# A change to a kernel

A Trainium2 kernel in raw Bass. Each change is traced through the code before it is run; then its result is given, and at the end why.

## The inputs

The reference program's inputs, by name, type and shape:

~~~text
x: float32 [32, 64, 1024]
itok_B_0_15: int32 [32]
itok_B_3_7: int32 [32]
L0_cond_weights: float32 [16, 64, 64]
L0_ffn_weight: float32 [1024, 1024]
L0_ffn_lora_A: float32 [8, 1024, 16]
L0_ffn_lora_B: float32 [8, 16, 1024]
L0_ffn_gw1: float32 [32, 1024]
L0_ffn_gb1: float32 [32]
L0_ffn_ln_gamma: float32 [32]
L0_ffn_ln_beta: float32 [32]
L0_ffn_gw2: float32 [8, 32]
L0_ffn_gb2: float32 [8]
L1_cond_weight: float32 [8, 1024, 1024]
L1_ffn_w_gate: float32 [2752, 1024]
L1_ffn_w_up: float32 [2752, 1024]
L1_ffn_w_down: float32 [1024, 2752]
~~~

## The kernel

This version passes the check below. Parts that the changes do not touch are left out, as marked.

~~~python
from contextlib import ExitStack
import concourse.bass as bass
from concourse import mybir
F32 = mybir.dt.float32
F16 = mybir.dt.float16
I8 = mybir.dt.int8
I32 = mybir.dt.int32
U8 = mybir.dt.uint8
I16 = mybir.dt.int16
ALU = mybir.AluOpType
ACT = mybir.ActivationFunctionType
X = mybir.AxisListType.X
ds = bass.ds
P = 128
NB, SEQ, D = 32, 64, 1024
NTOK = NB * SEQ
NT = NTOK // P
KC = D // P
H = D // 2
E, R, GH = 8, 16, 32
ER = E * R
CAPACITY = 3 * NTOK // E
NADP = 8
NSLOT = (NB + NADP) // 2
INNER = 2752
IC = (INNER + P - 1) // P
LAST = INNER - (IC - 1) * P
GRP = 512
HALF = GRP // 2
NP = IC // 2
NG = NTOK // GRP
TPG = GRP // P
READ_DUMMY, WRITE_DUMMY, SECOND_DUMMY = NB, NB + 2, NB + 3
ACT_COLS = (NB + 4) * SEQ
ACT_SCALE = 2.0 ** 4
WGT_SCALE = 2.0 ** 10
PROD = ACT_SCALE * WGT_SCALE
INTER_SCALE = 2.0 ** 4
ROUND = 1.5 * 2.0 ** 23 + 15360.0
BITS = 15360.0
LN_EPS = 1e-5
Q_EPS = 1e-5
NPIECE_G = 16
PIECE_G = INNER * D // P // NPIECE_G
NPIECE = 24
PIECE = -(-2 * INNER * D // P // NPIECE)
F_PERM, F_COND, F_READ, F_WRITE, F_SECOND, F_RANK, F_ADP, F_CUM, F_USED = 0, 32, 64, 84, 104, 124, 144, 152, 160
NFIELD = 161
NXR = 6
NX1 = 3
NSG = 3
NSD = 6
QT = NT // 4
MIXES = {0: (0, 1), 1: (2,), 2: (3,), 3: (4,), 4: (5,), 5: (6, 7), 6: (8,), 7: (9,), 8: (10,), 9: (11, 12), 10: (13,),
         11: (14,), 12: (15,)}
GATES = {1: (0, 1), 2: (2,), 3: (3,), 4: (4,), 5: (5, 6), 6: (7,), 7: (8,), 8: (9,), 9: (10, 11), 10: (12,), 11: (13,),
         12: (14,), 13: (15,)}
QUARTER_AT = {4: 0, 7: 1, 10: 2, 13: 3}
SUMS_AT = {**{m: (m - 1,) for m in range(1, 11)}, 11: (10, 11, 12), 12: (13, 14, 15)}
LAST_TURN = 12
CHUNK_AT = 9
PIECES_AT = {0: range(4, 8), 1: range(8, 10), 3: range(10, 16), 6: range(16, 22), 9: range(22, 24)}
TURNS = {**{k: (k + 1,) for k in range(4)}, 4: (5, 6), 5: (7,), 6: (8,), 7: (9,), 8: (10, 11), 9: (12,), 10: (13,),
         11: (14,), 12: (15,)}
LORAS = {**{k: (k + 2,) for k in range(3)}, 3: (5, 6), 4: (7,), 5: (8,), 6: (9,), 7: (10, 11), 8: (12,), 9: (13,),
         10: (14,), 11: (15,), 12: ()}
GATE_STEPS = ((1, 0, 0, True), (3, 3, 2, True), (4, 4, 1, True), (5, 5, 3, True),
              (2, 1, 0, False), (6, 2, 2, False), (0, 6, 3, False))
STEPS = ((1, 0, 0, True), (3, 3, 2, True), (4, 4, 1, True), (5, 5, 3, True),
         (0, 1, 0, False), (6, 2, 2, False), (2, 6, 3, False))
def build_program(nc, x, adapter_id, cond_id, cond_w, w0, lora_a, lora_b, gw1, gb1, ln_g, ln_b, gw2, gb2,
                  w1, w_gate, w_up, w_down, out):
    ctx = ExitStack()
    with ctx:
        def sb(name, shape, dt):
            return ctx.enter_context(nc.sbuf_tensor(name, shape, dt))
        def sem(name):
            return ctx.enter_context(nc.semaphore(name))
        w1s_dram = nc.dram_tensor("w1s_scratch", [NADP, KC, P, 2 * D], F16, kind="Internal").ap()
        x1_dram = nc.dram_tensor("x1_scratch", [NTOK, D], F32, kind="Internal").ap()
        wa_dram = nc.dram_tensor("wa_scratch", [NP, P, 2, 7 * H], F16, kind="Internal").ap()
        wb_dram = nc.dram_tensor("wb_scratch", [7, P, NP, H], F16, kind="Internal").ap()
# ... lines 83 to 114 left out
        def x1p(t):
            return act_f[:, :, t * SEQ:(t + 1) * SEQ]
        def rows_of(a):
            return a.rearrange("p (k c) -> p k c", k=2 * KC)
# ... lines 119 to 176 left out
        pair = [ctx.enter_context(nc.psum_tensor(f"pair{i}", [P, D], F32)) for i in range(4)]
        def q_bank(ic, kind):
            return bank16((6, 7, 6 if isinstance(ic, int) and ic < 3 else 4)[kind])
        def gate_bank(n, s):
            return pair[1][:, H:D] if isinstance(n, int) and n == 0 else pair[0][:, s * H:(s + 1) * H]
        def mix_pair(t):
            return pair[1 if t == 1 else 0]
        ix_ps = pair[0]
        def bank16(i):
            return pair[i // 2][:, (i % 2) * H:(i % 2 + 1) * H].bitcast(F16)
# ... lines 187 to 251 left out
        q_turned = [sem(f"q_turned{i}") for i in range(3)]
        q_out = [sem(f"q_out{i}") for i in range(3)]
        wa_step = sem("wa_step")
        wa_ready = sem("wa_ready")
# ... lines 256 to 258 left out
        wb_stored = sem("wb_stored")
# ... lines 260 to 294 left out
        def loop(eng, start, end):
            return nc.Fori(start, end, engines=bass.OrderedEngineSet([eng.engine]), hint_back_edge=True)
        def wait_if(eng, sem, n):
            if not isinstance(n, int) or n > 0:
                eng.wait_ge(sem, n)
        def at(a, i):
            if isinstance(i, int):
                return a[:, i]
            names = "bcd"[:len(a.shape) - 2]
            return a[:, ds(i, 1)].rearrange(f"p x {' '.join(names)} -> p (x {names[0]}) {' '.join(names[1:])}")
        def chunked(a):
            return a.rearrange("p (k c) -> p k c", k=KC)
        def field(eng, at, i, hi, least=0):
            return eng.value_load(ixi[0:1, ds(at + i, 1)], min_val=least, max_val=hi)
        wd_view = w_down.rearrange("(t p) i -> p t i", p=P)
        def load_q(eng, p, h, n, last=False, kinds=range(3)):
            rows, cols = ((IC - 1) * P, LAST) if last else ((p + h * NP) * P, P)
            for kind in kinds:
                if not isinstance(p, int) or n >= 2:
                    eng.wait_ge(q_turned[kind], n - 1)
# ... lines 315 to 322 left out
        def piece_cols(p):
            return p // 2 * PIECE, min(PIECE, INNER * D // P - p // 2 * PIECE)
        def piece_slot(p):
            return p if p < 4 else (p - 4) % NSD
        def load_piece(eng, p):
            at_p, n = piece_cols(p)
            s = piece_slot(p)
            if 4 <= p < 8 or p >= 10:
                eng.wait_ge((up_summed, down_summed)[p % 2], (p - (4 if p < 8 else NSD)) // 2 + 1)
            eng.dma_start(stat_in[s][:, 0:n], (up_flat, down_flat)[p % 2][:, at_p:at_p + n]).then_inc(piece_loaded[s], 16)
        def piece_count(p):
            s = piece_slot(p)
            return 16 * len([o for o in range(p + 1) if piece_slot(o) == s])
        def store_wa(eng, p, h, n):
            eng.wait_ge(wa_ready, n + 1)
            eng.dma_start(wa_dram[ds(p, 1), :, h].rearrange("a p n -> (a p) n"),
                          wa[h][:, 1:8, :].rearrange("p a b -> p (a b)")).then_inc(wa_stored[h], 16)
        def store_wb(eng, p):
            eng.wait_ge(wb_ready, p + 1)
            eng.dma_start(wb_dram[:, :, ds(p, 1), :].rearrange("o p a d -> p o (a d)"), wd[:, 0:7, :])\
               .then_inc(wb_stored, 16)
        def bank(s, i):
            return pair[2 * s + i // 2][:, (i % 2) * H:(i % 2 + 1) * H]
        W0_PAIR = (3, 1, 0, 2)
        FIRST = 5
        INDEX_ALL = 7
        FIRST_OPTIONAL = NSLOT - 3
        def stores(r):
            return 32 * (r + 1)
        def x1_stores(i):
            return 16 * len(range(i, NT, NX1))
# ... lines 354 to 356 left out
            def load_x(t):
                slot = t % NXR
                wait_if(sp, acc_released, t - NXR + 1)
                b0 = field(sp, F_PERM, 2 * t, NB - 1)
                b1 = field(sp, F_PERM, 2 * t + 1, NB - 1)
                sp.dma_start(x_nat[slot][0:SEQ, :], x_rows[ds(b0 * SEQ, SEQ), :]).then_inc(x_loaded[slot], 16)
                sp.dma_start(x_nat[slot][SEQ:P, :], x_rows[ds(b1 * SEQ, SEQ), :]).then_inc(x_loaded[slot], 16)
            def load_w(row_i, j):
                for q in range(4):
                    if j == 0:
                        sp.wait_ge(w0_transposed, q + 1)
                    else:
                        sp.wait_ge(w_low, 4 * j + q - 3)
                    sp.dma_start(w_nat[q], w1_rows[ds(row_i + (4 * (j % 2) + q) * P, P), :]).then_inc(w_loaded[q], 16)
            def load_sum(p):
                s = p % NSG
                if p < NSG:
                    sp.wait_ge(ag_high, 3)
                    sp.wait_ge(ag_low, 3)
                wait_if(sp, gate_summed, p - NSG + 1)
                sp.dma_start(stat_gate[s], gate_flat[:, p * PIECE_G:(p + 1) * PIECE_G]).then_inc(gate_loaded[s], 16)
# ... lines 378 to 407 left out
            def load_rank(r):
                for s in range(2):
                    sp.dma_start_transpose(w1_t[:, (r + 1) % 2, s],
                                           w1s_dram[r].rearrange("o p n -> (o p) n")[:, s * D:(s + 1) * D])\
                      .then_inc(w1_loaded, 16)
# ... lines 413 to 455 left out
            def load_products(q, o):
                wait_if(sp, step_done, q - 1)
                if q % 18 == 1:
                    sp.dma_start(ring_b[0][:, 0:FIRST], wb_dram[o][:, 0:FIRST]).then_inc(half_loaded, 16)
                    sp.dma_start(ring_b[0][:, FIRST:NP], wb_dram[o][:, FIRST:NP]).then_inc(step_loaded[0], 16)
                    return
                sp.dma_start(ring_b[(q + 1) % 2], wb_dram[o]).then_inc(step_loaded[(q + 1) % 2], 16)
            def load_unit(q, u, s):
                sp.wait_ge(step_done, q - 1)
                sp.dma_start(ring[s], wa_dram[ds(u, 1)].rearrange("a p h n -> (a p) (h n)"))\
                  .then_inc(step_loaded[s], 16)
            def load_res(g):
                for tt in range(TPG):
                    if tt == 0:
                        sp.wait_ge(inter_low, NP * (g + 1))
                    wait_if(sp, out_stored[tt], 32 * g)
                    sp.dma_start(res[tt], x1_dram[(TPG * g + tt) * P:(TPG * g + tt + 1) * P, :])\
                      .then_inc(res_loaded[tt], 16)
            def store_out(g, tt, done, n):
                m = TPG * g + tt
                b0 = field(sp, F_PERM, 2 * m, NB - 1)
                b1 = field(sp, F_PERM, 2 * m + 1, NB - 1)
                sp.wait_ge(done, n)
                sp.dma_start(out_rows[ds(b0 * SEQ, SEQ), :], res[tt][0:SEQ, :]).then_inc(out_stored[tt], 16)
                sp.dma_start(out_rows[ds(b1 * SEQ, SEQ), :], res[tt][SEQ:P, :]).then_inc(out_stored[tt], 16)
# ... lines 481 to 527 left out
            def load_cond(t, slot):
                c0 = field(pool, F_COND, 2 * t, 15)
                c1 = field(pool, F_COND, 2 * t + 1, 15)
                wait_if(pool, cond_loaded[slot], 8 * (t - slot))
                pool.dma_start(at(cond_bd[0:SEQ], t)[:, 0:SEQ], cond_rows[ds(c0 * SEQ, SEQ), :])\
                    .then_inc(cond_loaded[slot], 16)
                pool.dma_start(at(cond_bd[SEQ:P], t)[:, SEQ:P], cond_rows[ds(c1 * SEQ, SEQ), :])\
                    .then_inc(cond_loaded[slot], 16)
# ... lines 536 to 543 left out
            def low_inter(g, u, s):
                pool.wait_ge(inter_high, g * NP + u + 1)
                pool.tensor_tensor(at(iop[:, 1], u), st[s][:, 0:7], at(iop[:, 0], u), ALU.subtract)\
                    .then_inc(inter_low, 1)
# ... lines 548 to 553 left out
        def _(pe):
            def transpose8(dst, src, idn):
                for k in range(KC):
                    mm = pe.transpose(dst[:, k * P:(k + 1) * P], src[:, k * P:(k + 1) * P], idn[:, :])
                return mm
            def ix_sum(dst, lhs, rhs):
                return pe.matmul(dst, lhs, rhs, start=True, stop=True)
            def prep_w0(r):
                if r == 2:
                    pe.wait_ge(index_ready, INDEX_ALL)
                if r == 3:
                    pe.wait_ge(ag_low, 1)
                pe.wait_ge(w0_loaded[r], 16)
                wait_if(pe, w0_low, r - 3)
                transpose8(pair[W0_PAIR[r % 4]], w0_nat[r], ident).then_inc(w0_transposed, 1)
            pe.wait_ge(consts_ready, 3)
            pe.wait_ge(index_sorted, 1)
            ix_sum(ix_ps[0:1, 0:NB], ix_part, ix_onehot)
            ix_sum(ix_ps[0:1, NB:2 * NB], ix_cnd, ix_onehot)
            ix_sum(ix_ps[0:NB, 64:96], ix_adp_b, ix_onehot)
            ix_sum(ix_ps[0:NB, 96:97], ix_onehot, ix_adp).then_inc(index_sum, 1)
            pe.wait_ge(consts_ready, 7)
            prep_w0(0)
            pe.wait_ge(index_sorted, 2)
            ix_sum(ix_ps[0:NB, 97:98], ix_lt, ix_start)
            ix_sum(ix_ps[0:NB, 98:99], ix_le, ix_new)
            ix_sum(ix_ps[0:NB, 99:100], ix_shift, ix_adps1)
            ix_sum(ix_ps[0:NB, 100:101], ones[0:NB, 0:NB], ix_new).then_inc(index_sum, 1)
            prep_w0(1)
            pe.wait_ge(index_sorted, 3)
            for f, v_ in ((F_READ, ix_v[0]), (F_WRITE, ix_v[1]), (F_SECOND, ix_v[2]), (F_RANK, ix_v[3])):
                ix_sum(ix_ps[0:1, 128 + f:128 + f + NSLOT], v_, ix_pair)
            ix_sum(ix_ps[0:1, 128 + F_ADP:128 + F_ADP + NADP], ix_adps, ix_run)
            ix_sum(ix_ps[0:1, 128 + F_CUM:128 + F_CUM + NADP], ones[0:NB, 0:1], ix_upto).then_inc(index_sum, 1)
            pe.wait_ge(gw1_loaded, 16)
            for k in range(KC):
                mm = pe.transpose(pair[2][:, k * GH:(k + 1) * GH], gw1_nat[0:GH, k * P:(k + 1) * P],
                                  ident[0:GH, 0:GH])
            mm.then_inc(gw1_transposed, 1)
            for r in range(2, KC):
                prep_w0(r)
            def mix(t):
                slot = t % NXR
                pe.wait_ge(x_loaded[slot], 32 * (t // NXR + 1))
                pe.wait_ge(cond_loaded[t % 4], 32 * (t // 4 + 1))
                if t == 0:
                    pe.wait_ge(w0_low, KC - 1)
                if t > 1:
                    pe.wait_ge(y_low, t)
                for k in range(KC):
                    mm = pe.matmul(mix_pair(t)[:, k * P:(k + 1) * P], x_nat[slot][:, k * P:(k + 1) * P],
                                   at(cond_bd, t), start=True, stop=True)
                mm.then_inc(y_done, 1)
            def gate(t):
                s = t % 2
                if t == 0:
                    pe.wait_ge(ag_low, 3)
                pe.wait_ge(y_low, max(t + 1, 2))
                wait_if(pe, tmp_copied, t - 1)
                dst = pair[1][:, s * H:s * H + ER + GH]
                n = 0
                for k in range(KC):
                    for a, b in ((0, 0), (0, 1), (1, 0)):
                        mm = pe.matmul(dst, act_t[:, a, k, t * P:(t + 1) * P], ag[:, b, k, :],
                                       start=(n == 0), stop=(n == 3 * KC - 1))
                        n += 1
                mm.then_inc(tmp_done, 1)
            def main(t, quarters=range(4)):
                acc = pair[2 + t % 2]
                for q in quarters:
                    if q == 0:
                        pe.wait_ge(y_low, t + 1)
                        wait_if(pe, acc_released, t - 1)
                        if t < 2:
                            pe.wait_ge(w0_low, KC)
                    for k in (2 * q, 2 * q + 1):
                        for a, b in ((0, 0), (0, 1), (1, 0)):
                            for h in range(2):
                                mm = pe.matmul(acc[:, h * H:(h + 1) * H], act_t[:, a, k, t * P:(t + 1) * P],
                                               w0_t[:, 4 * h:4 * h + 4, b, k, :],
                                               start=(k == 0 and a + b == 0), stop=(k == KC - 1 and a == 1))
                    if q == 3:
                        mm.then_inc(main_done, 1)
            def lora_pair(t):
                return pair[t if t < 2 else 3]
            def lora(t):
                if t == 0:
                    pe.wait_ge(tmpw_low, 2)
                elif t == 2:
                    pe.wait_ge(acc_released, NT)
                elif t > 2:
                    pe.wait_ge(x1_ready, t)
                for a, b in ((0, 0), (0, 1), (1, 0)):
                    for h in range(2):
                        mm = pe.matmul(lora_pair(t)[:, h * H:(h + 1) * H], tmpw_t[:, a, t * P:(t + 1) * P],
                                       lb[:, b, h * H:(h + 1) * H], start=(a + b == 0), stop=(a == 1))
                mm.then_inc(lora_done, 1)
            def turn_x1(t):
                pe.wait_ge(x1_ready, t + 1)
                if t == 0:
                    pe.wait_ge(acc_released, NT - 1)
                else:
                    pe.wait_ge(x1_low, t)
                transpose8(pair[2], x1_nat[t % NX1], ident).then_inc(x1_transposed, 1)
            for m in range(NT - 1):
                mixes, gates = MIXES.get(m, ()), GATES.get(m, ())
                for t in mixes[:1]:
                    mix(t)
                for t in gates[:1]:
                    gate(t)
                for t in mixes[1:]:
                    mix(t)
                for t in gates[1:]:
                    gate(t)
                main(m)
                if m == NT - 3:
                    pe.wait_ge(count_ready, 1)
                    pe.wait_ge(tmp_copied, NT)
                    pe.matmul(pair[1][:, 0:2 * E], ones[:, :], cnt[:, :, :].rearrange("p a b -> p (a b)"),
                              start=True, stop=True).then_inc(totals_done, 1)
            pe.wait_ge(tmpw_ready, 1)
            pe.wait_ge(y_low, NT)
            for t in range(NT):
                mm = pe.transpose(pair[t // 8][:, (t % 8) * P:(t % 8 + 1) * P], tmp[:, t, 0:ER], ident[:, :])
                if t % 8 == 7:
                    mm.then_inc(tmpw_transposed, 1)
            main(NT - 1, (0, 1, 2))
            lora(0)
            main(NT - 1, (3,))
            turn_x1(0)
            lora(1)
            def linear(k, s, turn_at={}, lora_at={}):
                rank = field(pe, F_RANK, k, NADP - 1)
                at = field(pe, F_READ, k, NB * SEQ)
                if k == 0:
                    pe.wait_ge(acc_released, NT)
                if k < 2:
                    pe.wait_ge(x1_ready, k + 1)
                pe.wait_ge(x1_low, min(k + 1, NT))
                pe.wait_ge(w1_loaded, rank * 32 + 32)
                wait_if(pe, z_copied_a, k - 1)
                wait_if(pe, z_copied_v, k - 1)
                buf = (rank + 1) % 2
                n = 0
                for c in range(KC):
                    if c in turn_at:
                        wait_if(pe, z_low, k - 1)
                        turn_x1(turn_at[c])
                    if c in lora_at:
                        lora(lora_at[c])
                    for a, b in ((0, 0), (0, 1), (1, 0)):
                        for h in range(2):
                            mm = pe.matmul(pair[s][:, h * H:(h + 1) * H], act_t[:, a, c, ds(at, P)],
                                           w1_t[:, ds(buf, 1), b, c, h * H:(h + 1) * H].rearrange("p x o -> p (x o)"),
                                           start=(n == 0), stop=(n == 3 * KC - 1))
                        n += 1
                mm.then_inc(z_done, 1)
            def linear_t(k, s):
                pe.wait_ge(z_copied_a, k + 1)
                pe.wait_ge(z_copied_v, k + 1)
                pe.wait_ge(x1_low, max(TURNS[min(k + 1, LAST_TURN)]) + 1)
                wait_if(pe, z_low, k)
                transpose8(pair[2], z_nat[s], ident).then_inc(z_transposed, 1)
            pe.wait_ge(consts_ready, 9)
            for k in range(LAST_TURN + 1):
                turns, loras = TURNS[k], LORAS[k]
                linear(k, k % 2, {4: turns[0]} if len(turns) == 1 else {3: turns[0], 6: turns[1]},
                       {6: loras[0]} if len(loras) == 2 else {})
                if loras:
                    lora(loras[-1])
                if k > 0:
                    linear_t(k - 1, (k - 1) % 2)
            def halves(a):
                return a.bitcast(F16).rearrange("p (k c two) -> p k c two", k=KC, two=2)[:, :, :, 0]
            def turn_q(n, h, p, kinds=(2, 0, 1)):
                for kind in kinds:
                    pe.wait_ge(*((rounded[kind], n + 1) if kind else ((rounded[0], rounded_odd)[h], p + 1)))
                    if isinstance(n, int) and n < 3 and kind == 2:
                        pe.wait_ge(q_out[0], n + 1)
                    elif isinstance(n, int) and 0 < n <= 3 and kind == 0:
                        pe.wait_ge(q_out[2], n)
                    elif not isinstance(n, int) or n > 0:
                        pe.wait_ge(q_out[kind], n)
                    src = halves((wq_gate[h], wq_up[h], wq_down[h])[kind])
                    dst = q_bank(n, kind)
                    for k in range(KC):
                        mm = pe.transpose(dst[:, k * P:(k + 1) * P], src[:, k], ident16[:, :])
                    mm.then_inc(q_turned[kind], 1)
            def gate_up(n, s):
                pe.wait_ge(q_out[0], n + 1)
                pe.wait_ge(q_out[1], n + 1)
                wait_if(pe, prod_done, n - 1)
                if isinstance(n, int) and n == 0:
                    pe.wait_ge(z_copied_a, FIRST_OPTIONAL - 1)
                    pe.wait_ge(z_copied_v, FIRST_OPTIONAL - 1)
                if isinstance(n, int) and n == 1:
                    pe.wait_ge(gate_scaled, 1)
                for dst, first in ((gate_bank(n, s), 2), (pair[1][:, s * H:(s + 1) * H], 0)):
                    for k in range(KC):
                        for a in range(2):
                            mm = pe.matmul(dst,
                                           wa[s][:, first + k // 4, (k % 4) * P:(k % 4 + 1) * P],
                                           act_t[:, a, k, 0:GRP],
                                           start=(k == 0 and a == 0), stop=(k == KC - 1 and a == 1))
                mm.then_inc(gu_done, 1)
            k = FIRST_OPTIONAL
            pe.wait_ge(stat_summed, 3)
            pe.wait_ge(x1_ready, NT)
            pe.matmul(pair[3][:, 0:3], ones[:, :], ssum[:, 0:3], start=True, stop=True).then_inc(totals_done, 1)
            linear(k - 4, 1)
            linear_t(k - 5, 0)
            turn_q(0, 0, 0, (0, 1))
            linear(k - 3, 0)
            turn_q(0, 0, 0, (2,))
            linear_t(k - 4, 1)
            linear(k - 2, 1)
            turn_q(1, 1, 0, (0, 1))
            linear_t(k - 3, 0)
            linear(k - 1, 0)
            turn_q(1, 1, 0, (2,))
            linear_t(k - 2, 1)
            turn_q(2, 0, 1, (0, 1))
            pe.wait_ge(z_low, GRP // SEQ)
            gate_up(0, 0)
            linear_t(k - 1, 0)
            gate_up(1, 1)
            pe.wait_ge(z_low, k)
            pairs = field(pe, F_CUM, NADP - 1, NSLOT)
            with pe.If(pairs > k):
                pe.wait_ge(prod_done, 2)
                linear(k, (k) % 2)
                linear_t(k, (k) % 2)
                pe.wait_ge(z_low, k + 1)
                with pe.If(pairs > k + 1):
                    linear(k + 1, (k + 1) % 2)
                    linear_t(k + 1, (k + 1) % 2)
                    pe.wait_ge(z_low, k + 1 + 1)
                    with pe.If(pairs > k + 2):
                        linear(k + 2, (k + 2) % 2)
                        linear_t(k + 2, (k + 2) % 2)
                        pe.wait_ge(z_low, k + 2 + 1)
            def token_op(g, o, k):
                if o < 3:
                    at_g, quarter = g, (0, 2, 3)[o]
                else:
                    at_g, quarter = g - 1, o - 3
                c = at_g * GRP + quarter % 2 * HALF
                return [act_t[:, a, quarter // 2 * 4 + k, c:c + HALF] for a in range(2)]
            def unit(g, i, s):
                base = NP * (g - 1) + 2 * i + s
                s_bank = (s + g) % 2
                pe.wait_ge(step_loaded[s], 16 * i + 16 * (9 * g - 5 + s))
                if isinstance(i, int) and i == 0:
                    pe.wait_ge(t_low, 4 * g)
                    pe.wait_ge(out21_done, 2 * g - 1 + s)
                else:
                    pe.wait_ge(inter1_done, base - 1)
                for j in range(7):
                    o_a, o_b, b, opens = GATE_STEPS[j]
                    if j == 4:
                        pe.wait_ge(p1_copied, base + 1)
                    if j == 5:
                        pe.wait_ge(c22_step, 2 * base + 1)
                    if j == 6:
                        pe.wait_ge(c22_step, 2 * base + 2)
                    for h in (1, 0):
                        for k in range(KC // 2):
                            moving = token_op(g, o_b, k)
                            for a in range(2):
                                mm = pe.matmul(bank(s_bank, b)[:, (1 - h) * HALF:(2 - h) * HALF],
                                               ring_a[s][:, h, o_a, k], moving[a],
                                               start=(opens and h == 1 and k == 0 and a == 0),
                                               stop=((not opens or b == 1) and h == 0 and k == KC // 2 - 1
                                                     and a == 1),
                                               skip_group_check=True)
                    mm.then_inc(gs_done if j < 6 else step_done, 1)
            def down(g):
                for j in range(7):
                    o_a, o_b, b, opens = STEPS[j]
                    q = 18 * g + j
                    r = (q + 1) % 2
                    if j == 1:
                        pe.wait_ge(half_loaded, 16 * (g + 1))
                    else:
                        pe.wait_ge(step_loaded[r], 16 * (q // 2 + 1))
                    cut = (NP - 1, FIRST, NP)[min(j, 2)]
                    for part in (range(0, cut), range(cut, NP))[:2 if cut < NP else 1]:
                        if j == 1 and part[0] > 0:
                            pe.wait_ge(step_loaded[r], 16 * (q // 2 + 1))
                        for tp in range(2):
                            s_bank = (NP + g + tp) % 2
                            if j == 0 and part[0] == 0 and tp == 0:
                                pe.wait_ge(inter_low, NP * g + NP - 1)
                                if g == 0:
                                    for kind in range(3):
                                        pe.wait_ge(q_out[kind], IC)
                            if j == 0 and part[0] == 0 and tp == 1:
                                if g == 0:
                                    pe.wait_ge(prod_done, IC)
                                else:
                                    pe.wait_ge(inter1_done, NP * g)
                            if j == 0 and part[0] > 0 and tp == 0:
                                pe.wait_ge(inter_low, NP * g + NP)
                            if j == 4:
                                pe.wait_ge(dp1_copied, 2 * g + tp + 1)
                            if j == 5:
                                pe.wait_ge(du5_done, 2 * g + tp + 1)
                            if j == 6:
                                pe.wait_ge(out22_done, 2 * g + tp + 1)
                            for p in part:
                                for a in range(2):
                                    mm = pe.matmul(bank(s_bank, b), iop[:, a, p, o_a, tp * P:(tp + 1) * P],
                                                   ring_b[r][:, p], start=(opens and p == 0 and a == 0),
                                                   stop=(not opens or b == 1) and p == NP - 1 and a == 1,
                                                   skip_group_check=True)
                            if part[-1] == NP - 1:
                                mm.then_inc(dn_done if tp == 0 else step_done, 1)
            turn_q(2, 0, 1, (2,))
            with loop(pe, 1, NP - 1) as i:
                turn_q(2 * i + 1, 1, i)
                gate_up(2 * i, 0)
                turn_q(2 * i + 2, 0, i + 1)
                gate_up(2 * i + 1, 1)
            turn_q(IC - 1, 1, NP - 1)
            gate_up(IC - 2, 0)
            gate_up(IC - 1, 1)
            down(0)
            for g in range(1, NG):
                unit(g, 0, 0)
                unit(g, 0, 1)
                with loop(pe, 1, NP // 2) as i:
                    unit(g, i, 0)
                    unit(g, i, 1)
                unit(g, NP // 2, 0)
                down(g)
        @block.scalar
        def _(act):
            def high(dst, src, scale):
                return act.activation(dst, src, ACT.Copy, scale=scale)
            ps8 = [p[:, :].rearrange("p (k c) -> p k c", k=KC) for p in pair]
            def high_w0(r):
                act.wait_ge(w0_transposed, r + 1)
                high(w0_t[:, r, 0], ps8[W0_PAIR[r % 4]], WGT_SCALE).then_inc(w0_high, 1)
            def y_part(t):
                act.wait_ge(y_done, t + 1)
                high(act_t[:, 0, :, t * P:(t + 1) * P], chunked(mix_pair(t)), ACT_SCALE).then_inc(y_high, 1)
            def tmp_part(t):
                s = t % 2
                act.wait_ge(tmp_done, t + 1)
                high(tmp[:, t, :], pair[1][:, s * H:s * H + ER + GH], 1.0 / PROD).then_inc(tmp_copied, 1)
            def w_part(j, q):
                act.wait_ge(w_loaded[q], 16 * j + 16)
                wait_if(act, w_stored[q], 16 * j)
                high(w_split[q][:, 0], w_nat[q], WGT_SCALE).then_inc(w_high, 1)
            def store_w(j, q):
                act.wait_ge(w_low, 4 * j + q + 1)
                act.dma_start(w1s_rows[4 * j + q], w_split[q].rearrange("p s i -> p (s i)")).then_inc(w_stored[q], 16)
            def w_step(j):
                for q in range(4):
                    w_part(j, q)
                    if q > 0:
                        store_w(j, q - 1)
                store_w(j, 3)
            def sum_gate(p):
                s = p % NSG
                act.wait_ge(gate_loaded[s], 16 * (p // NSG + 1))
                act.activation(stat_gate[s], stat_gate[s], ACT.Abs, accum_out=stat_g[:, p:p + 1]).then_inc(gate_summed, 1)
            def gate_root(j):
                own = slice(j * QT, (j + 1) * QT)
                act.wait_ge(var_ready, j + 1)
                act.activation(row[:, 2, own], row[:, 1, own], ACT.Sqrt).then_inc(gate_std, 1)
            act.wait_ge(ids_loaded, 48)
            for r in range(1, KC, 2):
                act.dma_start(w0_nat[r], w0[r * P:(r + 1) * P, :]).then_inc(w0_loaded[r], 16)
                if r == 1:
                    act.dma_start(gw1_nat[0:GH, :], gw1).then_inc(gw1_loaded, 16)
            act.dma_start(lora_b_nat, lora_b.rearrange("e r o -> (e r) o")).then_inc(lora_loaded, 16)
            high_w0(0)
            high_w0(1)
            act.wait_ge(gw1_transposed, 1)
            high(ag[:, 0, :, ER:ER + GH], pair[2][:, 0:KC * GH].rearrange("p (k c) -> p k c", k=KC),
                 WGT_SCALE).then_inc(ag_high, 1)
            for r in range(2, KC):
                high_w0(r)
            for t in range(2):
                y_part(t)
            act.wait_ge(lora_loaded, 16 * (KC + 1))
            high(ag[:, 0, :, 0:ER], lora_a_nat.rearrange("p k e r -> p k (e r)"), WGT_SCALE).then_inc(ag_high, 1)
            high(lb[:, 0, :], lora_b_nat, WGT_SCALE).then_inc(ag_high, 1)
            used = field(act, F_USED, 0, NADP)
            for m in range(1, NT + 1):
                mixes, gates = MIXES.get(m, ()), GATES.get(m, ())
                for t in mixes[:1]:
                    y_part(t)
                for t in gates[:1]:
                    tmp_part(t)
                for t in mixes[1:]:
                    y_part(t)
                for t in gates[1:]:
                    tmp_part(t)
                if m == NT - 3:
                    gate_root(3)
                    act.wait_ge(var_ready, 5)
                    act.activation(row[:, 5, :], row[:, 4, :], ACT.Exp).then_inc(gate_std, 1)
                j = m - 1
                if j < 2:
                    w_step(j)
                else:
                    with act.If(used > j // 2):
                        w_step(j)
                if m - 1 in QUARTER_AT and m - 1 != NT - 3:
                    gate_root(QUARTER_AT[m - 1])
                for p in SUMS_AT.get(m, ()):
                    sum_gate(p)
            def sum_up(p):
                at_p, n = piece_cols(p)
                act.wait_ge(piece_loaded[piece_slot(p)], piece_count(p))
                act.activation(stat_in[piece_slot(p)][:, 0:n], stat_in[piece_slot(p)][:, 0:n], ACT.Abs,
                               accum_out=stat_u[:, p // 2:p // 2 + 1]).then_inc(up_summed, 1)
            for p in (0, 2):
                sum_up(p)
            for i in range(2):
                act.wait_ge(tmpw_transposed, i + 1)
                high(tmpw_t[:, 0, i * D:(i + 1) * D], pair[i][:, :], 1.0).then_inc(tmpw_high, 1)
            def store_x1(t):
                act.wait_ge(x1_ready, t + 1)
                act.dma_start(x1_dram[t * P:(t + 1) * P, :], x1_nat[t % NX1]).then_inc(x1_stored[t % NX1], 16)
            def x1_part(t):
                act.wait_ge(x1_transposed, t + 1)
                high(act_t[:, 0, :, t * P:(t + 1) * P], ps8[2], ACT_SCALE).then_inc(x1_high, 1)
            store_x1(0)
            x1_part(0)
            store_x1(1)
            def copy_z(k, s):
                act.wait_ge(z_done, k + 1)
                high(z_nat[s][:, 0:H], pair[s][:, 0:H], 1.0 / PROD).then_inc(z_copied_a, 1)
            def high_z(k):
                d0 = field(act, F_WRITE, k, WRITE_DUMMY * SEQ)
                d1 = field(act, F_SECOND, k, SECOND_DUMMY * SEQ)
                act.wait_ge(z_transposed, k + 1)
                high(act_t[:, 0, :, ds(d0, SEQ)], ps8[2][:, :, 0:SEQ], ACT_SCALE)
                high(act_t[:, 0, :, ds(d1, SEQ)], ps8[2][:, :, SEQ:P], ACT_SCALE).then_inc(z_high, 1)
            for k in range(LAST_TURN + 1):
                for p in PIECES_AT.get(k, ())[::2]:
                    sum_up(p)
                for t in TURNS[k]:
                    x1_part(t)
                for t in LORAS[k][:-1]:
                    store_x1(t)
                copy_z(k, k % 2)
                for t in LORAS[k][-1:]:
                    store_x1(t)
                if k > 0:
                    high_z(k - 1)
                if k == 6:
                    for p in range(22, NPIECE):
                        load_piece(act, p)
                if k == CHUNK_AT:
                    act.wait_ge(up_summed, NPIECE // 2)
                    act.wait_ge(down_summed, NPIECE // 2)
                    load_q(act, 0, 0, 0)
                    load_q(act, 0, 1, 1, kinds=(0, 1))
            act.wait_ge(x1_ready, NT)
            load_q(act, 0, 1, 1, kinds=(2,))
            def round_q(n, h, p):
                for kind in (1, 2):
                    act.wait_ge(clipped[kind], n + 1)
                    tile = (wq_gate[h], wq_up[h], wq_down[h])[kind]
                    act.activation(tile, tile, ACT.Copy, bias=ROUND, scale=inv[:, kind:kind + 1])\
                       .then_inc(rounded[kind], 1)
            def store_q(n, h, p, kinds=(2, 0, 1)):
                for kind in kinds:
                    act.wait_ge(q_turned[kind], n + 1)
                    src = q_bank(n, kind).bitcast(I16).rearrange("p (a b) -> p a b", a=2)
                    if kind == 0 and (not isinstance(n, int) or n >= 2):
                        act.wait_ge(gu_done, n - 1)
                        act.wait_ge(wa_stored[h], 16 * p)
                    if kind == 2 and h == 0:
                        wait_if(act, wb_stored, 16 * p)
                    if kind < 2:
                        dst = wa[h][:, 2 - 2 * kind:4 - 2 * kind]
                    else:
                        dst = wd[:, 0:8:7] if h == 0 else wd[:, 1:3]
                    act.activation(dst, src, ACT.Copy, bias=-BITS).then_inc(q_out[kind], 1)
            def scale_gate(n, s):
                act.wait_ge(gu_done, n + 1)
                wait_if(act, prod_done, n - 1)
                act.activation(gate_s[s], gate_bank(n, s), ACT.Copy, scale=inter_c[:, 0:1]).then_inc(gate_scaled, 1)
            def high_inter(g, u, s):
                act.wait_ge(st_ready, g * NP + u + 1)
                act.activation(at(iop[:, 0], u), st[s][:, 0:7], ACT.Copy).then_inc(inter_high, 1)
            def copy_p1(g, u, s):
                base = NP * (g - 1) + u
                act.wait_ge(gs_done, 6 * base + 1)
                wait_if(act, u2_done, base)
                act.activation(p1_s, bank((s + g) % 2, 0), ACT.Copy).then_inc(p1_copied, 1)
            def down(g):
                for tp in range(2):
                    if tp == 0:
                        act.wait_ge(dn_done, 7 * g + 1)
                    else:
                        act.wait_ge(step_done, 18 * g + 1)
                    if g == 0 and tp == 0:
                        for h in range(2):
                            act.wait_ge(wa_stored[h], 16 * NP)
                    if g > 0:
                        act.wait_ge(inter1_done, NP * g)
                    act.activation(dp1[tp], bank((NP + g + tp) % 2, 0), ACT.Copy).then_inc(dp1_copied, 1)
            def high_t(g, k):
                act.wait_ge(t_ready, 4 * g + k + 1)
                act.activation(act_t[:, 0, k::4, g * GRP:(g + 1) * GRP],
                               t32[:, :, :].rearrange("p (q a) c -> p q (a c)", q=2), ACT.Copy).then_inc(t_high, 1)
            k = FIRST_OPTIONAL
            act.wait_ge(scales_ready, 1)
            round_q(0, 0, 0)
            copy_z(k - 4, 1)
            high_z(k - 5)
            for s in range(NX1):
                act.wait_ge(x1_stored[s], x1_stores(s))
            store_q(0, 0, 0, (0, 1))
            round_q(1, 1, 0)
            copy_z(k - 3, 0)
            store_q(0, 0, 0, (2,))
            high_z(k - 4)
            copy_z(k - 2, 1)
            store_q(1, 1, 0, (0, 1))
            high_z(k - 3)
            round_q(2, 0, 1)
            copy_z(k - 1, 0)
            store_q(1, 1, 0, (2,))
            high_z(k - 2)
            scale_gate(0, 0)
            store_q(2, 0, 1, (0, 1))
            high_z(k - 1)
            round_q(3, 1, 1)
            scale_gate(1, 1)
            pairs = field(act, F_CUM, NADP - 1, NSLOT)
            with act.If(pairs > k):
                copy_z(k, (k) % 2)
                high_z(k)
                with act.If(pairs > k + 1):
                    copy_z(k + 1, (k + 1) % 2)
                    high_z(k + 1)
                    with act.If(pairs > k + 2):
                        copy_z(k + 2, (k + 2) % 2)
                        high_z(k + 2)
            for m in range(2, 5):
                if m > 2:
                    scale_gate(m - 1, (m - 1) % 2)
                if m == 2:
                    store_q(2, 0, 1, (2,))
                store_q(m + 1, (m + 1) % 2, (m + 1) // 2)
                round_q(m + 2, m % 2, m // 2 + 1)
                if m % 2 == 0:
                    high_inter(0, m // 2 - 1, (m // 2 - 1) % 2)
            with act.Fori(1, 4) as i:
                for c in range(1, 5):
                    m = 4 * i + c
                    scale_gate(m - 1, (c - 1) % 2)
                    store_q(m + 1, (c + 1) % 2, 2 * i + (c + 1) // 2)
                    round_q(m + 2, c % 2, 2 * i + c // 2 + 1)
                    if c % 2 == 0:
                        high_inter(0, 2 * i + c // 2 - 1, (c // 2 - 1) % 2)
            for m in range(17, IC + 1):
                scale_gate(m - 1, (m - 1) % 2)
                if m < IC - 1:
                    store_q(m + 1, (m + 1) % 2, (m + 1) // 2)
                if m < IC - 2:
                    round_q(m + 2, m % 2, m // 2 + 1)
                if m % 2 == 0:
                    high_inter(0, m // 2 - 1, (m // 2 - 1) % 2)
            for g in range(NG):
                if g > 0:
                    copy_p1(g, 0, 0)
                    with act.Fori(0, NP // 2) as i:
                        copy_p1(g, 2 * i + 1, 1)
                        high_inter(g, 2 * i, 0)
                        copy_p1(g, 2 * i + 2, 0)
                        high_inter(g, 2 * i + 1, 1)
                    high_inter(g, NP - 1, 0)
                if g < NG - 1:
                    high_t(g, 0)
                down(g)
                if g < NG - 1:
                    for k in range(1, KC // 2):
                        high_t(g, k)
        @block.vector
        def _(v):
            ps8 = [p[:, :].rearrange("p (k c) -> p k c", k=KC) for p in pair]
            def low(dst, src, scale, hi):
                return v.scalar_tensor_tensor(out=dst, in0=src, scalar=scale, in1=hi,
                                              op0=ALU.mult, op1=ALU.subtract)
            step = [0]
            def then(instruction):
                step[0] += 1
                instruction.then_inc(scalar_step, 1)
                v.wait_ge(scalar_step, step[0])
            def compare(dst, row, column, op, scale=None):
                if scale is None:
                    return v.tensor_scalar(dst, row, column, None, op)
                return v.tensor_scalar(dst, row, column, scale, op, ALU.mult)
            nums = iota[0:NB, :]
            v.wait_ge(consts_ready, 2)
            then(v.tensor_copy(iota[:, :], iota_i[:, :]))
            then(v.tensor_copy(ix_part, part_i[0:NB, :]))
            v.wait_ge(ids_loaded, 48)
            then(v.tensor_copy(ix_adp, ids_col_i[:, 0:1]))
            then(v.tensor_copy(ix_cnd, ids_col_i[:, 1:2]))
            then(v.tensor_copy(ix_adp_r, ids_row_i))
            then(v.scalar_tensor_tensor(out=ix_key_r, in0=ix_adp_r, scalar=float(NB), in1=nums,
                                        op0=ALU.mult, op1=ALU.add))
            then(v.scalar_tensor_tensor(out=ix_key, in0=ix_adp, scalar=float(NB), in1=ix_part,
                                        op0=ALU.mult, op1=ALU.add))
            then(v.tensor_copy(ix_adp_b, ix_adp.broadcast_to([NB, NB])))
            then(compare(ix_tmp, ix_key_r, ix_key, ALU.is_lt))
            then(v.tensor_reduce(ix_rank, ix_tmp, X, ALU.add))
            compare(ix_onehot, nums, ix_rank, ALU.is_equal).then_inc(index_sorted, 1)
            v.tensor_scalar(ix_lt, nums, ix_part, None, ALU.is_gt).then_inc(scalar_step, 1)
            v.tensor_scalar(ix_le, nums, ix_part, None, ALU.is_ge).then_inc(scalar_step, 1)
            v.tensor_scalar(ix_shift, nums, 1.0, ix_part, ALU.add, ALU.is_equal).then_inc(scalar_step, 1)
            step[0] += 3
            v.wait_ge(index_sum, 1)
            v.tensor_copy(ixi[:, 0:F_READ], ix_ps[0:1, 0:2 * NB]).then_inc(index_ready, 1)
            then(v.tensor_copy(ix_adps, ix_ps[0:NB, 96:97]))
            then(v.tensor_scalar(ix_adps1, ix_adps, 1.0, None, ALU.add))
            then(compare(ix_tmp, ix_ps[0:NB, 64:96], ix_adps, ALU.is_lt))
            then(v.tensor_reduce(ix_first, ix_tmp, X, ALU.add))
            then(v.tensor_tensor(ix_since, ix_part, ix_first, ALU.subtract))
            then(v.tensor_copy(odd_i, ix_since))
            then(v.tensor_scalar(odd_i, odd_i, 1, None, ALU.bitwise_and))
            then(v.tensor_copy(ix_start, odd_i))
            then(v.tensor_scalar(ix_start, ix_start, -1.0, 1.0, ALU.mult, ALU.add))
            v.tensor_scalar(ix_new, ix_since, 0.0, None, ALU.is_equal).then_inc(index_sorted, 1)
            v.wait_ge(index_sum, 2)
            then(v.tensor_copy(ix_before, ix_ps[0:NB, 97:98]))
            then(v.tensor_scalar(ix_gm, ix_ps[0:NB, 98:99], -1.0, None, ALU.add))
            then(v.tensor_tensor(ix_nxt, ix_ps[0:NB, 99:100], ix_adps1, ALU.is_equal))
            then(v.tensor_copy(ix_used, ix_ps[0:NB, 100:101]))
            then(v.tensor_scalar(ix_last, ix_used, -1.0, None, ALU.add))
            then(v.tensor_scalar(ix_v[0], ix_part, float(SEQ), float(-READ_DUMMY * SEQ), ALU.mult, ALU.add))
            then(v.tensor_scalar(ix_v[1], ix_part, float(SEQ), float(-WRITE_DUMMY * SEQ), ALU.mult, ALU.add))
# ... lines 1195 to 1207 left out
            def low_w0(r):
                v.wait_ge(w0_high, r + 1)
                low(w0_t[:, r, 1], ps8[W0_PAIR[r % 4]], WGT_SCALE, w0_t[:, r, 0]).then_inc(w0_low, 1)
            def low_y(t):
                v.wait_ge(y_high, t + 1)
                low(act_t[:, 1, :, t * P:(t + 1) * P], chunked(mix_pair(t)), ACT_SCALE, act_t[:, 0, :, t * P:(t + 1) * P])\
                    .then_inc(y_low, 1)
            def w_step(j):
                for q in range(4):
                    v.wait_ge(w_high, 4 * j + q + 1)
                    low(w_split[q][:, 1], w_nat[q], WGT_SCALE, w_split[q][:, 0]).then_inc(w_low, 1)
            def main_part(t):
                slot = t % NXR
                v.wait_ge(main_done, t + 1)
                v.wait_ge(tmp_done, t + 1)
                v.scalar_tensor_tensor(out=x1p(t), in0=rows_of(pair[2 + t % 2][:, :]), scalar=1.0 / PROD,
                                       in1=rows_of(x_nat[slot]), op0=ALU.mult, op1=ALU.add).then_inc(acc_released, 1)
            def gthen(instruction):
                step[0] += 1
                instruction.then_inc(scalar_step, 1)
                v.wait_ge(scalar_step, step[0])
            def per_channel(a, n=NT):
                return a.unsqueeze(1).broadcast_to([P, n, a.shape[1]])
            def per_token(a, n):
                return a.unsqueeze(2).broadcast_to([P, a.shape[1], n])
# ... lines 1233 to 1271 left out
                def choose(top, one):
                    gthen(v.tensor_reduce(top, gt[:, own], X, ALU.max))
                    gthen(v.tensor_tensor(is_top[:, own], gt[:, own], per_token(top, E), ALU.is_equal))
                    gthen(v.scalar_tensor_tensor(out=gl[:, own], in0=is_top[:, own], scalar=-float(E),
                                                 in1=per_channel(iota[:, 0:E], QT), op0=ALU.mult, op1=ALU.add))
                    gthen(v.tensor_reduce(total[:, own], gl[:, own], X, ALU.min))
                    gthen(v.tensor_tensor(one, gl[:, own], per_token(total[:, own], E), ALU.is_equal))
# ... lines 1279 to 1304 left out
            def x1_sum(t):
                v.wait_ge(lora_done, t + 1)
                if t >= NX1:
                    v.wait_ge(x1_transposed, t - NX1 + 1)
                    v.wait_ge(x1_stored[t % NX1], 16 * (t // NX1))
                acc = pair[t if t < 2 else 3]
                v.scalar_tensor_tensor(out=rows_of(x1_nat[t % NX1]), in0=rows_of(acc[:, :]), scalar=1.0 / PROD,
                                       in1=x1p(t), op0=ALU.mult, op1=ALU.add).then_inc(x1_ready, 1)
            def low_x1(t):
                v.wait_ge(x1_high, t + 1)
                low(act_t[:, 1, :, t * P:(t + 1) * P], ps8[2], ACT_SCALE, act_t[:, 0, :, t * P:(t + 1) * P])\
                    .then_inc(x1_low, 1)
# ... lines 1317 to 1357 left out
            def sum_down(p):
                at_p, n = piece_cols(p)
                v.wait_ge(piece_loaded[piece_slot(p)], piece_count(p))
                v.tensor_reduce(stat_d[:, p // 2:p // 2 + 1], stat_in[piece_slot(p)][:, 0:n], X, ALU.add,
                                apply_absolute_value=True).then_inc(down_summed, 1)
# ... lines 1363 to 1374 left out
            def copy_z(k, s):
                v.wait_ge(z_done, k + 1)
                v.tensor_scalar(z_nat[s][:, H:D], pair[s][:, H:D], 1.0 / PROD, None, ALU.mult).then_inc(z_copied_v, 1)
            def low_z(k, last=False):
                d0 = field(v, F_WRITE, k, WRITE_DUMMY * SEQ)
                d1 = field(v, F_SECOND, k, SECOND_DUMMY * SEQ)
                v.wait_ge(z_high, k + 1)
                low(act_t[:, 1, :, ds(d0, SEQ)], ps8[2][:, :, 0:SEQ], ACT_SCALE, act_t[:, 0, :, ds(d0, SEQ)])
                low(act_t[:, 1, :, ds(d1, SEQ)], ps8[2][:, :, SEQ:P], ACT_SCALE, act_t[:, 0, :, ds(d1, SEQ)])\
                    .then_inc(z_low, 1)
# ... lines 1385 to 1414 left out
            def turn_b(p):
                v.wait_ge(q_out[2], 2 * p + 2)
                v.tensor_tensor(wd[:, 3], wd[:, 7], wd[:, 0], ALU.subtract).then_inc(wb_step, 1)
                v.tensor_tensor(wd[:, 5], wd[:, 2], wd[:, 7], ALU.subtract).then_inc(wb_step, 1)
                v.wait_ge(wb_step, 3 * p + 2)
                v.tensor_tensor(wd[:, 4], wd[:, 5], wd[:, 0], ALU.add).then_inc(wb_step, 1)
                v.wait_ge(wb_step, 3 * p + 3)
                v.tensor_tensor(wd[:, 6], wd[:, 1], wd[:, 4], ALU.subtract).then_inc(wb_ready, 1)
            def low_inter(u, s):
                v.wait_ge(inter_high, u + 1)
                v.tensor_tensor(at(iop[:, 1], u), st[s][:, 0:7], at(iop[:, 0], u), ALU.subtract).then_inc(inter_low, 1)
            def turn_a(n, h):
                t = wa[h]
                v.wait_ge(q_out[0], n + 1)
                v.wait_ge(q_out[1], n + 1)
                v.tensor_tensor(t[:, 4], t[:, 0], t[:, 1], ALU.add).then_inc(wa_step, 1)
                v.tensor_tensor(t[:, 6], t[:, 2], t[:, 0], ALU.subtract).then_inc(wa_step, 1)
                v.wait_ge(wa_step, 3 * n + 2)
                v.tensor_tensor(t[:, 5], t[:, 4], t[:, 2], ALU.subtract).then_inc(wa_step, 1)
                v.wait_ge(wa_step, 3 * n + 3)
                v.tensor_tensor(t[:, 7], t[:, 3], t[:, 5], ALU.subtract).then_inc(wa_ready, 1)
            def inter_sums(s, steps):
                t = st[s]
                v.tensor_tensor(t[:, 3], t[:, 7], t[:, 2], ALU.add).then_inc(st_step, 1)
                v.tensor_tensor(t[:, 5], t[:, 1], t[:, 7], ALU.subtract).then_inc(st_step, 1)
                v.wait_ge(st_step, steps + 2)
                v.tensor_tensor(t[:, 4], t[:, 3], t[:, 1], ALU.subtract).then_inc(st_step, 1)
                v.wait_ge(st_step, steps + 3)
                v.tensor_tensor(t[:, 6], t[:, 0], t[:, 4], ALU.subtract).then_inc(st_ready, 1)
# ... lines 1444 to 1505 left out
                def wait_product(j, tp):
                    if tp == 0:
                        v.wait_ge(dn_done, 7 * g + j + 1)
                    else:
                        v.wait_ge(step_done, 18 * g + j + 1)
                def onto(dst, src):
                    return v.scalar_tensor_tensor(out=dst, in0=src, scalar=out_c[:, 0:1], in1=dst,
                                                  op0=ALU.mult, op1=ALU.add)
# ... lines 1514 to 1631 left out
_INS = ['x', 'itok_B_3_7', 'itok_B_0_15', 'L0_cond_weights', 'L0_ffn_weight', 'L0_ffn_lora_A', 'L0_ffn_lora_B',
        'L0_ffn_gw1', 'L0_ffn_gb1', 'L0_ffn_ln_gamma', 'L0_ffn_ln_beta', 'L0_ffn_gw2', 'L0_ffn_gb2',
        'L1_cond_weight', 'L1_ffn_w_gate', 'L1_ffn_w_up', 'L1_ffn_w_down']
def kernel(**inputs):
# ... lines 1636 to 1641 left out
    for name in _INS:
        a = _np.ascontiguousarray(inputs[name])
        arrays[f"in_{name}"] = a
        args.append(nc.dram_tensor(f"in_{name}", a.shape, _mybir.dt.from_np(a.dtype), kind="ExternalInput").ap())
    args.append(nc.dram_tensor("out", (NB, SEQ, D), F32, kind="ExternalOutput").ap())
# ... lines 1647 to 1650 left out
~~~

## The check

Each version is built for the chip and then run in the instruction-level simulator with its race detector on. The run must end, and the outputs must be finite and agree with the reference within bounds. A version can fail by a data race, a semaphore race, a deadlock, NaN or inf, wrong values, a read of memory that it has not written, or a refusal by the build. The simulator fills memory that was never written with NaN and refuses most reads of bytes that still belong to an earlier tile.

## Change 1, to the kernel above

~~~diff
--- before.py
+++ after.py
@@ -725,7 +725,7 @@
                     linear_t(k - 1, (k - 1) % 2)
             def halves(a):
                 return a.bitcast(F16).rearrange("p (k c two) -> p k c two", k=KC, two=2)[:, :, :, 0]
-            def turn_q(n, h, p, kinds=(2, 0, 1)):
+            def turn_q(n, h, p, kinds=(0, 1, 2)):
                 for kind in kinds:
                     pe.wait_ge(*((rounded[kind], n + 1) if kind else ((rounded[0], rounded_odd)[h], p + 1)))
                     if isinstance(n, int) and n < 3 and kind == 2:
@@ -1021,7 +1021,7 @@
                     tile = (wq_gate[h], wq_up[h], wq_down[h])[kind]
                     act.activation(tile, tile, ACT.Copy, bias=ROUND, scale=inv[:, kind:kind + 1])\
                        .then_inc(rounded[kind], 1)
-            def store_q(n, h, p, kinds=(2, 0, 1)):
+            def store_q(n, h, p, kinds=(0, 1, 2)):
                 for kind in kinds:
                     act.wait_ge(q_turned[kind], n + 1)
                     src = q_bank(n, kind).bitcast(I16).rearrange("p (a b) -> p a b", a=2)
~~~

### Trace

1. The diff has two hunks.
   - Hunk 1: the default `kinds` of `turn_q` on PE goes from (2, 0, 1) to (0, 1, 2). It touches the PSUM banks from `q_bank`, the waits on `rounded`, `rounded_odd` and `q_out`, and the increments of `q_turned`.
   - Hunk 2: the same default changes in `store_q` on ACT. It touches the same banks as reads, the writes of `wa[h]` and `wd`, the waits on `q_turned`, `gu_done`, `wa_stored` and `wb_stored`, and the increments of `q_out`.

2. Which calls use the default? The calls for n = 0, 1, 2 all pass explicit kinds. On PE, the default serves `turn_q(2 * i + 1, 1, i)`, `turn_q(2 * i + 2, 0, i + 1)` and `turn_q(IC - 1, 1, NP - 1)`. INNER = 2752 gives IC = 22 and NP = 11, so i runs 1..9 and n runs 3..20, then n = 21. On ACT, the default serves `store_q(m + 1, ...)` from m = 2, so n = 3..21. The two sides agree on the new order.

3. Banks: `(6, 7, 6 if isinstance(ic, int) and ic < 3 else 4)[kind]`. For n = 0, 1, 2, kinds 0 and 2 share bank 6. From n = 3, kind 2 uses bank 4. ACT's n = 3, 4, 5 are ints and not below 3, so ACT also reads bank 4. Writer and reader pick the same bank.

4. Could the ACT order starve a wait? `store_q` kind 0 for n waits for `gu_done` at n-1, which is `gate_up(n-2)`. PE issues that before `turn_q(n)`, and `scale_gate(m - 1)` has already waited for the same count. `wa_stored[h]` at 16*p needs `turn_a(n-2)`, whose `q_out[0]` and `q_out[1]` counts came two trips earlier. Kind 2 of n now sits behind these waits, but `turn_b` needs only `q_out[2]` and none of the printed waits leads back. No cycle shows there. The caller order on the vector engine is left out.

5. Does moving kind 2 of `store_q` expose `wa` or `wd`? Kind 0 still precedes kind 1, so the `gu_done` and `wa_stored` waits still cover both writes to `wa[h]`. Kind 2 with h == 0 keeps its own `wb_stored` wait, and h == 1 follows it on the same queue. That closes.

6. Steady state on PE, n = 10: kind 0 waits for `q_out[0]` at 10, kind 1 for `q_out[1]` at 10, and kind 2 for `q_out[2]` at 10. The banks are 6, 7 and 4, each last read by its own kind, so each wait covers the previous read. n = 21 is an int above 3 and takes the `n > 0` branch with the same waits. Both close.

7. The first trip is the hand-over of bank 6. Before the loop, PE runs `turn_q(2, 0, 1, (2,))`, writing bank 6 with kind 2 and raising `q_turned[2]` to 3. ACT reads that bank in `store_q(2, 0, 1, (2,))` and then raises `q_out[2]` to 3. Next PE enters the loop at i = 1, n = 3. What holds kind 0 of n = 3 off bank 6?

8. The branch `0 < n <= 3 and kind == 0` would wait for `q_out[2]`, but it requires `isinstance(n, int)`. In the loop n is `2 * i + 1` of a runtime index, so the branch taken is `pe.wait_ge(q_out[kind], n)`. For kind 0 this is `q_out[0]` at 3, already met by `store_q(2, 0, 1, (0, 1))`; PE itself waited for it before the kind 2 transposes. In the old order kind 2 came first and waited for `q_out[2]` at 3, which also protected the kind 0 write behind it. Now that wait follows kinds 0 and 1.

9. Does another wait supply the order? The other wait is `rounded_odd` at p + 1 = 2, a signal that gate tile n = 3 is rounded. Its producer is in left-out `quantize` lines. By its visible purpose it depends on the loaded tile and on kind 0's turn of n = 1, and nothing printed ties it to ACT's kind 2 read of n = 2. `gate_up(2)` comes only after `turn_q(3)`.

10. So PE may write the n = 3 gate transposes into bank 6 immediately after the n = 2 down transposes, while ACT is reading them or has yet to start. ACT's instruction starts only after `q_turned[2]` reaches 3, so the overlap is likely. The Trainium skill's PSUM page says the hardware does not arbitrate between a TensorE write and a ScalarE read of one bank and quadrant; it raises a collision and the reader mostly gets wrong data.

11. Weighing: the banks, the ACT-side guards and the steady trips hold, and no deadlock appears. The unordered pair is PE's kind 0 write of bank 6 at n = 3 against ACT's kind 2 read at n = 2. The race detector should report it before any values are compared. The remaining doubt is an unseen chain through `rounded_odd`.

Verdict before the run: it fails with a data race (chance of passing: 6 in 100).

### Result

The version failed with a data race.

~~~text
PsumBankConflict: PSUM bank conflict (core 0): Activation READ(pair3) and the earlier PE WRITE(pair3) both use PSUM bank 6, partitions 0-31, and nothing orders them: the earlier instruction is PE instruction #2704 and engine Activation is only synchronized with PE instructions through #2696.
Prior Instruction I-12481 :  PE Matmult out=[dt.float16@pair3_set+896:[[2048, 128], [1, 128]]] in=[dt.float16@ident16_set:[[128, 128], [1, 128]], dt.float16@region_q_set+1792:[[33792, 128], [2, 128]]] start_tensor_calc=True stop_tensor_calc=True is_transpose=True tile_size=(128, 128) tile_position=(0, 0)  update:S[q_turned0]++1
Current Instruction I-17189 : ACT Activation wait:S[wb_stored]>=16 out=[dt.float16@region_q_set+4096:[[33792, 128], [3584, 2], [1, 512]]] in=[dt.int16@pair3_set:[[2048, 128], [1, 1024]], -15360, 1, 0] func=ActivationFunctionType.Copy  update:S[q_out2]++1
~~~

## Trying a fix

Steps 7 to 10 found it: PE #2704, updating `q_turned0`, is kind 0 of n = 3; the ACT read, waiting `wb_stored` >= 16, is kind 2 of n = 2. PE needs `q_out[2]` at 3 once, so one wait before the loop suffices.

~~~diff
--- before.py
+++ after.py
@@ -870,4 +870,5 @@
                                 mm.then_inc(dn_done if tp == 0 else step_done, 1)
             turn_q(2, 0, 1, (2,))
+            pe.wait_ge(q_out[2], 3)
             with loop(pe, 1, NP - 1) as i:
                 turn_q(2 * i + 1, 1, i)
~~~

`q_out[2]` reaches 3 only when ACT has finished the kind 2 read of bank 6, so the n = 3 gate transposes follow it. The original order made PE wait for the same count at the same place, so PE gains no new cycle. From n = 3 the three kinds use separate banks. What remains is ACT's later kind 2 store, which a left-out vector order might turn into a deadlock; that is unlikely. Chance of passing: 88 in 100.

The patched version passed the check.

The run confirms that the race is gone and that the new order ends without a deadlock in the simulator; the patched version was not run on a chip. The patch cures the fault and keeps both hunks. It gives up the overlap of PE's n = 3 gate transposes with ACT's kind 2 read at n = 2, which shared a bank and could not safely overlap.

## Why change 1 failed

The deciding rule is that a TensorE write must be ordered against another engine's read of the same PSUM bank and quadrant, and must come after that read where it overwrites the data still to be read; it follows from the code and the Trainium skill's PSUM page. Before the change, the loop's leading kind 2 wait gave that order to the kind 0 write behind it. A chip would be harmed too: the bank may be overwritten before ACT copies it.

The trace in hindsight. The cause was reached, and steps 7 and 8 decided it: they named the shared bank and the wait that the loop's runtime n skips. Step 9 rested on a guess about the left-out producer of `rounded_odd`, and the message settles that doubt, since the detector found no order between the two accesses. Step 4 left the vector engine's order open. The patched version keeps the new order and ends, so that order does not deadlock in the simulator. The trace named no second fault.

To carry over. When a change reorders buffers served in a loop, check the first trip after the peeled calls: find which bank changed owner there, and whether the wait for its last reader came only from the item that used to be first. A special case guarded by `isinstance(n, int)` does not apply to a runtime index.
